# A change to a kernel

A Trainium2 kernel in Tile for eight cores. Each change is traced through the code before it is run; then its result is given, and at the end why.

## The inputs

From the reference program:

~~~python
kernel_name = 'mk_adj_ffn_d2_adj_r2_ffb9df'
~~~

The reference program's inputs, by name, type and shape, before any split over the cores:

~~~text
x: bfloat16 [2048, 128]
adj: bfloat16 [2048, 2048]
L0_gnn_W: bfloat16 [128, 128]
L0_gnn_bias: bfloat16 [128]
L0_gnn_b: bfloat16 [1]
L0_ffn_gate_w: bfloat16 [128, 16]
L0_ffn_gate_b: bfloat16 [16]
L0_ffn_w1: bfloat16 [16, 128, 256]
L0_ffn_w2: bfloat16 [16, 128, 256]
L0_ffn_w3: bfloat16 [16, 256, 128]
L1_gnn_W1: bfloat16 [64, 128]
L1_gnn_W2: bfloat16 [64, 64]
L1_gnn_W3: bfloat16 [64, 128]
L1_gnn_U1: bfloat16 [2, 128, 128]
L1_gnn_U2: bfloat16 [2, 128, 128]
L1_gnn_ln_g: bfloat16 [128]
L1_gnn_ln_b: bfloat16 [128]
L1_ffn_Wr: bfloat16 [128, 8]
L1_ffn_br: bfloat16 [8]
L1_ffn_W1: bfloat16 [8, 128, 256]
L1_ffn_b1: bfloat16 [8, 256]
L1_ffn_W2: bfloat16 [8, 256, 128]
L1_ffn_b2: bfloat16 [8, 128]
L1_ffn_gamma: bfloat16 [128]
L1_ffn_beta: bfloat16 [128]
~~~

## The kernel

This version passes the check below. Parts that the changes do not touch are left out, as marked.

~~~python
import math
from contextlib import ExitStack
import concourse.bass as bass
from concourse import mybir
from concourse.masks import make_identity
F = mybir.ActivationFunctionType
A = mybir.AluOpType
AX = mybir.AxisListType
BF = mybir.dt.bfloat16
F32 = mybir.dt.float32
PSUM = bass.MemoryType.PSUM
GROUPS = [list(range(8))]
NB = 16
ROWS = ("core_a", "core_b", "hbm")
EPS = 1e-5
TOPS = [48, 40]
SLOTS = 32
N_BISECT = 8
BIG = 2.0**30
RANGE = 2700.0
N_FULL = 10
RANGE_FULL = 20800.0
def input_shard_spec():
    return {"adj": (ROWS, None)}
def kernel(tc, ins, outs):
# ... lines 26 to 30 left out
    with es:
        const = es.enter_context(tc.tile_pool(name="const", bufs=1))
        act = es.enter_context(tc.tile_pool(name="act", bufs=1))
        wk = es.enter_context(tc.tile_pool(name="wk", bufs=2))
        sm = es.enter_context(tc.tile_pool(name="sm", bufs=3))
        s0es = ExitStack()
        es.enter_context(s0es)
        s0 = s0es.enter_context(tc.tile_pool(name="s0", bufs=1))
        pid = sy.partition_id()
        x_all = s0.tile([128, 8, 2, 128], BF, name="x_all")
# ... lines 41 to 43 left out
        x_own = act.tile([128, 2, 128], BF, name="x_own")
# ... lines 45 to 48 left out
        adj = s0.tile([128, 2, 2048], BF, name="adj")
        sy.dma_start(out=adj[:], in_=ins["adj"].rearrange("(p a) j -> p a j", a=2))
        def load(name, shape, ap, eng=sy):
            t = const.tile(shape, BF, name=name)
            eng.dma_start(out=t[:], in_=ap)
            return t
# ... lines 55 to 76 left out
        ident = const.tile([128, 128], BF, name="ident")
        make_identity(nc, ident[:])
        identf = const.tile([128, 128], F32, name="identf")
        g.tensor_copy(identf[:], ident[:])
        ones_row = const.tile([1, 256], BF, name="ones_row")
        v.memset(ones_row[:], 1.0)
        mhalf = const.tile([128, 2], F32, name="mhalf")
        v.memset(mhalf[:], -0.5)
        Ghi = const.tile([128, 128], BF, name="Ghi")
        Glo = const.tile([128, 128], BF, name="Glo")
        WT = const.tile([128, 5, 128], BF, name="WT")
        adjT = act.tile([128, NB, 2, 128], BF, name="adjT")
        x1 = act.tile([128, 2, 128], F32, name="x1")
        x2 = act.tile([128, 2, 128], F32, name="x2")
        x3 = act.tile([128, 2, 128], F32, name="x3")
        def layernorm2(src, dst_fn, tag, then=lambda a: None, st0=None):
            rs = sm.tile([128, 2], F32, name="rs_" + tag)
            mvs = []
            last = None
            for a in range(2):
                st = st0
                if a or st0 is None:
                    st = sm.tile([128, 6], F32, name=f"st_{tag}{a}")
                    v.bn_stats(st[:], src[:, a, :])
                mv = sm.tile([128, 2], F32, name=f"mv_{tag}{a}")
# ... lines 102 to 109 left out
        with ExitStack() as ph:
            p_tr = ph.enter_context(tc.tile_pool(name="p_tr", bufs=1, space=PSUM))
            p_xt = ph.enter_context(tc.tile_pool(name="p_xt", bufs=2, space=PSUM))
            p_s = ph.enter_context(tc.tile_pool(name="p_s", bufs=2, space=PSUM))
            p_acc = ph.enter_context(tc.tile_pool(name="p_acc", bufs=1, space=PSUM))
            wk0 = ph.enter_context(tc.tile_pool(name="wk0", bufs=2))
            xb = x_all[:].rearrange("p r a d -> p (r a) d")
            x0 = s0.tile([128, NB, 132], BF, name="x0")
            g.memset(x0[:, :, 128:132], 1.0)
            xn = s0.tile([128, NB, 128], BF, name="xn")
            xnT = s0.tile([128, NB, 128], BF, name="xnT")
            xno = s0.tile([128, 2, 128], BF, name="xno")
            xnoT = s0.tile([128, 256], BF, name="xnoT")
            st = s0.tile([128, 18, 6], F32, name="st_x")
            mu = s0.tile([128, 18], F32, name="mu_x")
            sq = s0.tile([128, 18], F32, name="sq_x")
            dm = s0.tile([128, 18], F32, name="dm_x")
            sd = s0.tile([128, 2, 18], F32, name="sd_x")
            rr = s0.tile([128, 2, 18], F32, name="rr_x")
            eps = const.tile([128, 1], F32, name="eps")
            v.memset(eps[:], EPS)
            b8 = const.tile([128, 1], F32, name="b8")
            xb1 = wk.tile([128, 2, 128], F32, name="xb1")
            adjr = adj[:].rearrange("q c (r p a) -> q c r a p", r=8, a=2)
            def moments():
                v.tensor_tensor(mu[:], st[:, :, 1], st[:, :, 4], A.add)
                v.tensor_tensor(dm[:], st[:, :, 1], st[:, :, 4], A.subtract)
                v.tensor_tensor(sq[:], st[:, :, 2], st[:, :, 5], A.add)
                v.scalar_tensor_tensor(dm[:], dm[:], 32.0, dm[:], A.mult, A.mult)
                v.tensor_scalar(mu[:], mu[:], 0.5, None, A.mult)
                v.tensor_tensor(sq[:], sq[:], dm[:], A.add)
                s.activation(sd[:, 0, :], sq[:], F.Sqrt)
                s.activation(sd[:, 1, :], sq[:], F.Sqrt, scale=1.0 / 128, bias=eps[:, 0:1])
                v.reciprocal(rr[:], sd[:])
            def unit(q):
                for k in range(4 * q, 4 * q + 4):
                    v.tensor_scalar(xn[:, k, :], xb[:, k, :], mu[:, k : k + 1], rr[:, 0, k : k + 1], A.subtract, A.mult)
            def normal(q, eng):
                for k in range(4 * q, 4 * q + 4):
                    eng.tensor_scalar(x0[:, k, 0:128], xb[:, k, :], mu[:, k : k + 1], rr[:, 1, k : k + 1], A.subtract, A.mult)
            def turn_adj(q, pool, name, copy):
                pt = pool.tile([128, 4, 2, 128], BF, name=name)
                for kk in range(4):
                    k = q * 4 + kk
                    for c in range(2):
                        pe.transpose(pt[:, kk, c, :], adjr[:, c, k // 2, k % 2, :], ident[:])
                return lambda: copy(adjT[:, q * 4 : q * 4 + 4], pt[:])
            def turn_x(q):
                pt = p_xt.tile([128, 4, 128], BF, name="px")
                for kk in range(4):
                    pe.transpose(pt[:, kk, :], xn[:, q * 4 + kk, :], ident[:])
                return lambda: v.tensor_copy(xnT[:, q * 4 : q * 4 + 4, :], pt[:])
            sp, ex = {}, {}
            def scores(q):
                sp[q] = p_s.tile([128, 4, 256], F32, name="sp")
                for kk in range(4):
                    pe.matmul(sp[q][:, kk, :], lhsT=xnT[:, q * 4 + kk, :], rhs=xnoT[:], start=True, stop=True)
            def weights(q):
                th = wk0.tile([128, 4, 256], F32, name="th")
                s.activation(th[:], sp[q][:], F.Tanh, scale=b8[:, 0:1])
                ex[q] = wk0.tile([128, 4, 256], BF, name="ex")
                s.activation(ex[q][:], th[:], F.Exp, scale=8.0)
            o_ps = p_acc.tile([128, 2, 132], F32, name="o_ps")
            ams = {}
            def masked(q):
                ams[q] = wk0.tile([128, 4, 2, 128], BF, name="am")
                v.tensor_tensor(
                    ams[q][:].rearrange("p k a q -> p (k a q)"),
                    ex[q][:].rearrange("p k i -> p (k i)"),
                    adjT[:, q * 4 : q * 4 + 4].rearrange("p k a q -> p (k a q)"),
                    A.mult,
                )
            def gather(q):
                am = ams[q]
                for kk in range(4):
                    k = q * 4 + kk
                    for a in range(2):
                        pe.matmul(
                            o_ps[:, a, 0:129], lhsT=am[:, kk, a, :], rhs=x0[:, k, 0:129],
                            start=(k == 0 and a == 0), stop=(k == NB - 1 and a == 1),
                        )
            g.tensor_tensor(xb1[:], x_own[:], bias0[:].unsqueeze(1).to_broadcast([128, 2, 128]), A.add)
            E_ = mybir.EngineType
            with tc.manual_schedule(engines={E_.PE, E_.DVE, E_.Activation}):
# ... lines 194 to 203 left out
                junk = sm.tile([128, 1], F32, name="junk0")
# ... lines 205 to 209 left out
                pt = p_xt.tile([128, 4, 128], BF, name="px")
# ... lines 211 to 243 left out
                pt = p_xt.tile([128, 4, 128], BF, name="px")
                pe.transpose(pt[:, 0, :], W0[:], ident[:])
                v.tensor_copy(WT[:, 0, :], pt[:, 0, :])
                junk = sm.tile([128, 1], F32, name="junk0")
# ... lines 248 to 250 left out
                spare = p_tr.tile([128, 4, 2, 128], BF, name="pt")
# ... lines 252 to 255 left out
                on = sm.tile([128, 2, 128], BF, name="on")
                onT = sm.tile([128, 2, 128], BF, name="onT")
                rz = sm.tile([128, 2], F32, name="rz")
                pw = p_s.tile([128, 2, 128], F32, name="sp")
                pts = [p_xt.tile([128, 4, 128], BF, name="px") for _ in range(2)]
# ... lines 261 to 269 left out
        with ExitStack() as ph:
            p_h = ph.enter_context(tc.tile_pool(name="p_h", bufs=2, space=PSUM))
            p_m = ph.enter_context(tc.tile_pool(name="p_m", bufs=2, space=PSUM))
            p_o = ph.enter_context(tc.tile_pool(name="p_o", bufs=1, space=PSUM))
            wk1 = ph.enter_context(tc.tile_pool(name="wk1", bufs=3))
            s1 = ph.enter_context(tc.tile_pool(name="s1", bufs=1))
            p_w = ph.enter_context(tc.tile_pool(name="p_w", bufs=1, space=PSUM))
            warm = p_w.tile([128, 512], F32, name="warm")
            some = w1[:, 0:2, :].rearrange("p e h -> p (e h)")
            def warm_up(n):
                for _ in range(n):
                    pe.matmul(warm[:], lhsT=ident[:], rhs=some, start=True, stop=True)
            lg = p_m.tile([128, 2, 16], F32, name="m")
            xl = wk.tile([128, 2, 128], BF, name="xl")
            xlT = act.tile([128, 256], BF, name="xlT")
            m8 = sm.tile([128, 2, 8], F32, name="gm8")
            gd = sm.tile([128, 2], F32, name="gd")
            gt = sm.tile([128, 2], F32, name="gt")
            Db = wk.tile([128, 2, 16], BF, name="Db")
            DA = sm.tile([128, 2, 16], F32, name="DA")
            DB = sm.tile([128, 2, 16], F32, name="DB")
            D = wk.tile([128, 2, 16], F32, name="D")
            Thi = s1.tile([64, 128], BF, name="Thi")
            Tlo = s1.tile([64, 128], BF, name="Tlo")
            h1s, sls, xss, diags = {}, {}, {}, {}
            def gate_in(e):
                h1s[e] = p_h.tile([128, 2, 256], F32, name="h1")
                for q in range(2):
                    pe.matmul(h1s[e][:, q, :], lhsT=w1[:, e, q::2], rhs=xlT[:], start=True, stop=True)
            def gate_out(e):
                sls[e] = s1.tile([128, 2, 256], BF, name=f"sl{e % 5}")
                s.activation(sls[e][:], h1s[e][:], F.Silu)
            def gate(e):
                gate_in(e)
                gate_out(e)
            def diagonals(e2):
                dg = diags[e2] = s1.tile([128, 2, 2, 128], BF, name=f"dg{e2}")
# ... lines 307 to 318 left out
            def weigh(e2, apart=False):
                if not apart:
                    ps = p_m.tile([128, 2, 256], F32, name="m")
                xss[e2] = wk1.tile([128, 2, 256], BF, name="xs")
                for ee in range(2):
                    if apart:
                        ps = p_m.tile([128, 2, 256], F32, name="m")
# ... lines 326 to 334 left out
            with tc.manual_schedule(engines={E_.PE, E_.DVE, E_.Activation}):
# ... lines 336 to 339 left out
                tps = p_h.tile([64, 128], F32, name="h2")
                pe.matmul(tps[:], lhsT=A2[:], rhs=A3[:], start=True, stop=True)
                s.copy(Thi[:], tps[:])
                ptw = p_h.tile([128, 8, 128], BF, name="h2")
# ... lines 344 to 347 left out
                pt = p_m.tile([128, 2, 128], BF, name="m")
                def turn(a):
                    pe.transpose(pt[:, a, :], xl[:, a, :], ident[:])
                    s.copy(xlT[:, a * 128 : a * 128 + 128], pt[:, a, :])
                    warm_up(1)
                layernorm2(x1, lambda a: xl[:, a, :], "f0", turn)
# ... lines 354 to 377 left out
                dT = p_w.tile([16, 2, 128], BF, name="warm")
                for a in range(2):
                    pe.transpose(dT[:, a, :], Db[:, a, :], ident[:])
                DT = s1.tile([16, 256], BF, name="DT")
                s.copy(DT[:], dT[:].rearrange("e a q -> e (a q)"))
                gate(3)
            Dd = tc.dram_tile([16, 256], BF, name="Dd")
            Dall = s1.tile([128, 8, 256], BF, name="Dall")
            sy.dma_start(out=Dd[:], in_=DT[:])
            sy.dma_start(out=Dall[:], in_=Dd[8:16].partition_broadcast(128))
            for e2 in range(4, 8):
                xss[e2] = s1.tile([128, 2, 256], BF, name=f"xs{e2}")
# ... lines 390 to 393 left out
            def expert_out(e, hd):
                for a in range(2):
                    for q in range(2):
                        pe.matmul(
                            po[:, a, :], lhsT=hd[:, q, a * 128 : a * 128 + 128], rhs=w3[:, e, q, :],
                            start=(e == 0 and q == 0 and a == 0), stop=(e == 15 and q == 1 and a == 1),
                        )
            with tc.manual_schedule(engines={E_.PE, E_.DVE, E_.Activation}):
                h2s, hds = {}, {}
                def value(e):
                    h2s[e] = p_h.tile([128, 2, 256], F32, name="h2")
                    for q in range(2):
                        pe.matmul(h2s[e][:, q, :], lhsT=w2[:, e, q::2], rhs=xss[e // 2][:, e % 2, :], start=True, stop=True)
                value(0)
                weigh(1)
                po = p_o.tile([128, 2, 128], F32, name="po")
                for e in range(16):
# ... lines 411 to 414 left out
                    hds[e] = wk1.tile([128, 2, 256], BF, name="hd")
                    v.tensor_tensor(hds[e][:], h2s[e][:], sls[e][:], A.mult)
                    if e == 6:
                        gps = p_w.tile([128, 128], F32, name="warm")
                        pe.matmul(gps[:], lhsT=A1[:], rhs=Thi[:], start=True, stop=False)
                        pe.matmul(gps[:], lhsT=A1[:], rhs=Tlo[:], start=False, stop=True)
                        s.copy(Ghi[:], gps[:])
                    if e == 8:
                        v.tensor_tensor(Glo[:], gps[:], Ghi[:], A.subtract)
# ... lines 424 to 428 left out
            junk = sm.tile([128, 1], F32, name="junk0")
            s.activation(junk[:], sls[15][:, 0, 0:1], F.Exp)
            with tc.manual_schedule(engines={E_.DVE}):
                g0_st = sm.tile([128, 6], F32, name="st_g0")
# ... lines 433 to 435 left out
        with ExitStack() as ph:
            p_f = ph.enter_context(tc.tile_pool(name="p_f", bufs=2, space=PSUM))
            s2 = ph.enter_context(tc.tile_pool(name="s2", bufs=1))
            def send(cc, n, dst, src):
                inc = cc.remote_dma_broadcast_einops(dst, src, remote_sem=cc.sems[n], repeat="R p c -> S p R c")
                cc.wait_inc(cc.sems[n], inc, acquire=[dst])
            def transpose_own(src, dst, copy):
                pt = p_f.tile([128, 2, 128], BF, name="pf")
                for a in range(2):
                    pe.transpose(pt[:, a, :], src[:, a, 0:128], ident[:])
                copy(dst[:], pt[:].rearrange("p a q -> p (a q)"))
            Wrf = const.tile([128, 8], F32, name="Wrf")
            all_d = const.tile([128, 128], BF, name="all_d")
            g.memset(all_d[:], 1.0 / 128)
            wm = p_f.tile([128, 8], F32, name="pf")
            pe.matmul(wm[:], lhsT=all_d[:], rhs=Wr[:], start=True, stop=True)
            wms = sm.tile([128, 8], F32, name="wms")
            s.copy(wms[:], wm[:])
            ones_col = const.tile([128, 1], BF, name="ones_col")
            v.memset(ones_col[:], 1.0)
            zeros = const.tile([128, max(TOPS)], F32, name="zeros")
            v.memset(zeros[:], 0.0)
            before = const.tile([128, 128], BF, name="before")
# ... lines 459 to 465 left out
            slot_of = const.tile([128, 4, SLOTS], F32, name="slot_of")
            g.iota(slot_of[:], pattern=[[0, 4], [1, SLOTS]], base=0, channel_multiplier=-1, allow_small_or_imprecise_dtypes=True)
            quarters = const.tile([128, 4, SLOTS], F32, name="quarters")
            g.memset(quarters[:], 0.0)
            for q in range(4):
                g.affine_select(
                    out=quarters[:], in_=quarters[:], compare_op=A.not_equal, fill=BIG, base=-SLOTS * q,
                    pattern=[[0, 4], [-1, SLOTS]], channel_multiplier=1,
                )
            minus = const.tile([3, 1], BF, name="minus")
            g.memset(minus[:], -BIG)
            ends = const.tile([128, N_BISECT, 2], F32, name="ends")
# ... lines 478 to 482 left out
            Xo = [act.tile([128, 264], BF, name=f"Xo{k}") for k in range(2)]
            Xfo = [act.tile([128, 264], BF, name=f"Xfo{k}") for k in range(2)]
            XoT = [act.tile([128, 256], BF, name=f"XoT{k}") for k in range(2)]
            XfT = [act.tile([128, 256], BF, name=f"XfT{k}") for k in range(2)]
            Xg0 = s2.tile([128, 8, 264], BF, name="Xg0")
            Xfg = s2.tile([128, 8, 264], BF, name="Xfg")
            XTg = [s2.tile([128, 2, 8, 128], BF, name=f"XTg{k}") for k in range(2)]
            XU = s2.tile([128, NB, 132], BF, name="XU")
            hh0 = s2.tile([128, 2, 128], F32, name="hh0")
            hh = s2.tile([128, 2, 128], F32, name="hh")
            def r3(t):
                return t[:].rearrange("p (a c) -> p a c", a=2)
            for t in Xo[:1] + Xfo[:1]:
                g.memset(r3(t)[:, :, 128:132], 1.0)
            PTs = [s2.tile([128, 256], BF, name=f"PT{k}") for k in range(2)]
            def flip(step, a):
                pt = p_f.tile([128, 128], BF, name="pf")
                pe.transpose(pt[:], r3(Xo[step])[:, a, 0:128], ident[:])
                s.copy(XoT[step][:, a * 128 : a * 128 + 128], pt[:])
            def project(step, a):
                c = slice(a * 128, a * 128 + 128)
                pp = p_f.tile([128, 128], F32, name="pf")
                pe.matmul(pp[:], lhsT=Ghi[:], rhs=XoT[step][:, c], start=True, stop=False)
                pe.matmul(pp[:], lhsT=Glo[:], rhs=XoT[step][:, c], start=False, stop=True)
                s.copy(PTs[step][:, c], pp[:])
            rdeg = act.tile([128, 2], F32, name="rdeg")
            def propagate_f(step, src_g, src_own):
# ... lines 510 to 512 left out
                def piece(a, k4):
                    def run():
                        if k4 == 0:
                            pf[a] = p_f.tile([128, 132], F32, name="pf")
                            pe.matmul(pf[a][:, 0:129], lhsT=ident[:], rhs=so[:, a, 0:129], start=True, stop=False)
                        for k in range(4 * k4, 4 * k4 + 4):
                            pe.matmul(pf[a][:, 0:129], lhsT=adjT[:, k, a, :], rhs=sg[:, k, 0:129], start=False, stop=(k == NB - 1))
                        if k4 == 3 and step:
                            scaled(a)
                    return run
                def scaled(a):
                    if step == 0:
                        v.reciprocal(rdeg[:, a : a + 1], pf[a][:, 128:129])
                    s.activation(r3(Xfo[step])[:, a, 0:128], pf[a][:, 0:128], F.Copy, scale=rdeg[:, a : a + 1])
                return [piece(a, k4) for a in range(2) for k4 in range(4)] + [
                    lambda a=a: scaled(a) for a in range(2) if step == 0
                ] + [
                    lambda: transpose_own(r3(Xfo[step]), XfT[step], s.copy)
                ]
            def run(*lists):
                for n in range(max(map(len, lists))):
                    for one in lists:
                        if n < len(one):
                            one[n]()
            LOWEST = 0.1 / 0.9 / 2048 * (1.0 - 2.0**-9)
            def bisection(n_steps, span, goal, mass, out_, tag):
                t = [sm.tile([128, 1], F32, name="ts" + tag)]
                def one(k):
# ... lines 541 to 543 left out
                    up = sm.tile([128, 1], F32, name="up" + tag)
                    F_k = [None]
                    def weigh():
                        F_k[0] = mass(t[0][:, 0:1])
                    def decide():
                        v.tensor_scalar(up[:], F_k[0], goal, c * (r - 1.0 / r), A.is_ge, A.mult)
                    def move():
                        told = t[0]
                        t[0] = out_ if last else sm.tile([128, 1], F32, name="t" + tag)
                        v.scalar_tensor_tensor(t[0][:], up[:], c / r, told[:], A.add, A.mult)
# ... lines 554 to 557 left out
            def bisection_q(goal, goal_row, Ec, place_m, out_, keep, tag):
                t = [sm.tile([128, 1], F32, name="ts" + tag)]
                m = [None]
                def start():
                    v.tensor_scalar(t[0][:], goal, LOWEST * math.sqrt(RANGE), None, A.mult)
                def weigh(k):
                    lh = sm.tile([128, 2], F32, name="lh" + tag)
                    g.tensor_tensor(lh[:], t[0][:, 0:1].to_broadcast([128, 2]), ends[:, k, :], A.mult)
                    if k + 1 == N_BISECT:
                        g.tensor_tensor(lh[:], lh[:], keep[:], A.mult)
                    m[0] = (place_m(), lh)
                    pe.matmul(m[0][0][:], lhsT=goal_row[:], rhs=minus[:], start=True, stop=False)
                    Fk = sm.tile([128, 1], F32, name="Fk" + tag)
                    scratch = wk.tile([128, 512], BF, name="sc" + tag)
                    v.scalar_tensor_tensor(scratch[:], Ec[:], t[0][:, 0:1], Ec[:], A.is_gt, A.mult, accum_out=Fk[:])
                    m[0] += (Fk,)
                def total():
                    pe.matmul(m[0][0][:], lhsT=quarters[:].rearrange("p q s -> p (q s)"), rhs=m[0][2][:], start=False, stop=True)
                def move(k):
                    t[0] = out_ if k + 1 == N_BISECT else sm.tile([128, 1], F32, name="t" + tag)
                    mm, lh, _ = m[0]
                    v.tensor_scalar(t[0][:], mm[:, 0:1], lh[:, 0:1], lh[:, 1:2], A.max, A.min)
                return start, weigh, move, total
            def attention(step, xg, finale, early, side, before_apply, search):
                TOP = TOPS[step]
                xt = XTg[step][:].rearrange("d a r c -> d (a r c)")
                PT = PTs[step]
                ET = s2.tile([128, 2, NB, 128], BF, name="ET")
                Es = [s2.tile([128, 2048], BF, name=f"E{a}") for a in range(2)]
                Z, T, c32, srt, nm, zz, t, tfb, good, parts, Ez, PR, T3 = ([None, None] for _ in range(13))
                flag = sm.tile([1, 1], mybir.dt.int32, name="flag")
                Mi = {(a, h): wk.tile([128, 1024], BF, name=f"Mi{a}{h}") for a in range(2) for h in range(2)}
                def warm_up(to, n):
                    for _ in range(n):
                        pe.matmul(to[:], lhsT=ident[:], rhs=Es[0][:, 0:512], start=True, stop=True)
                keep = [s2.tile([128, 2], F32, name=f"keep{a}") for a in range(2)] if search else None
                tb = [s2.tile([128, 128], BF, name=f"tb{a}") for a in range(2)] if search else None
                def mark(a, h):
                    if search:
                        v.tensor_tensor(
                            Mi[a, h][:].rearrange("p (k q) -> p k q", k=8), ET[:, a, 8 * h : 8 * h + 8, :],
                            tb[a][:].unsqueeze(1).to_broadcast([128, 8, 128]), A.is_ge,
                        )
                        return
                    v.tensor_scalar(Mi[a, h][:], Es[a][:, h * 1024 : h * 1024 + 1024], t[a][:, 0:1], None, A.is_gt)
                def sort(a):
                    srt[a] = sm.tile([128, TOP + 1], F32, name=f"srt{a}")
                    rest = [c32[a][:].rearrange("p k e -> p (k e)")]
                    def top(q):
                        v.max(srt[a][:, 8 * q : 8 * q + 8], rest[0])
                    def drop(q):
                        left = wk.tile([128, 128], F32, name=f"left{a}")
                        v.match_replace(left[:], srt[a][:, 8 * q : 8 * q + 8], rest[0], -3e38)
                        rest[0] = left[:]
# ... lines 612 to 617 left out
                def settle(a, e):
                    pre = sm.tile([128, TOP + 1], F32, name=f"pre{a}")
                    up = sm.tile([128, TOP], F32, name=f"upto{a}")
                    low = sm.tile([128, 1], F32, name=f"low{a}")
                    full = sm.tile([128, 1], F32, name=f"full{a}")
                    good[a] = sm.tile([128, 1], BF, name=f"good{a}")
                    t[a] = sm.tile([128, 1], BF if search else F32, name=f"t{a}{step}")
                    def scan():
                        v.memset(pre[:, 0:1], 0.0)
                        v.tensor_tensor_scan(pre[:, 1:], e[:, 0:TOP], zeros[:, 0:TOP], 0.0, A.add, A.add)
                    def count():
                        v.scalar_tensor_tensor(good[a][:], low[:], e[:, TOP : TOP + 1], full[:], A.is_gt, A.mult)
# ... lines 630 to 637 left out
                def totals(a):
                    return [
                        lambda: v.tensor_reduce(Z[a][:], zz[a][:], AX.X, A.add),
                        lambda: v.tensor_scalar(T[a][:], Z[a][:], 0.9, None, A.mult),
                    ]
# ... lines 643 to 646 left out
                with tc.tile_pool(name=f"p_S{step}", bufs=6, space=PSUM, reuse_waits="tile") as p_S:
                    for a in range(2):
                        c32[a] = sm.tile([128, NB, 8], F32, name=f"c32{a}")
                        tfb[a] = sm.tile([128, 1], F32, name=f"tfb{a}")
                        nm[a] = sm.tile([128, 1], F32, name=f"nm{a}")
                        zz[a] = sm.tile([128, 4], F32, name=f"zz{a}")
                        Z[a] = sm.tile([128, 1], F32, name=f"Z{a}")
                        T[a] = sm.tile([128, 1], F32, name=f"T{a}")
                        parts[a] = []
                        for c0 in range(0, 2048, 512):
                            pool, name = (p_f, "pf") if a and c0 >= 1024 else (p_S, "S")
                            sp = pool.tile([128, 512], F32, name=name)
# ... lines 659 to 666 left out
                        for n, (sp, c0) in enumerate(parts[a]):
                            s.activation(Es[a][:, c0 : c0 + 512], sp[:], F.Exp, bias=nm[a][:, 0:1], accum_out=zz[a][:, n : n + 1])
                    turned = {}
                    def turn_E(a, h):
                        pt = turned[a, h] = p_S.tile([128, 8, 128], BF, name="S")
                        for kk in range(8):
                            k = h * 8 + kk
                            pe.transpose(pt[:, kk, :], Es[a][:, k * 128 : k * 128 + 128], ident[:])
                    def keep_E(a, h):
                        s.copy(ET[:, a, h * 8 : h * 8 + 8, :], turned[a, h][:])
                    turn_E(0, 0)
                    turn_E(0, 1)
                    if not search:
                        warm_up(p_S.tile([128, 512], F32, name="S"), 4)
# ... lines 681 to 689 left out
                    for a in range(2):
                        Ez[a] = sm.tile([128, TOP + 1], BF, name=f"e{a}")
# ... lines 692 to 701 left out
                p_C = p_Cs.enter_context(tc.tile_pool(name=f"p_C{step}", bufs=1, space=PSUM, reuse_waits="tile"))
                if search:
                    bank = {"fb": 1, "m0": 5, "m1": 0, "ec0": 4, "ec1": 2, "x": 3}
                else:
                    bank = {"fb": 5, "x": 2, "t00": 0, "t01": 1, "t10": 3, "t11": 4}
                def turn_mark(a, h):
                    for kk in range(8):
                        pe.transpose(mts[a, h][:, kk, :], Mi[a, h][:, kk * 128 : kk * 128 + 128], ident[:])
                def p_tile(shape, name):
                    return p_C.tile(shape, F32, name=name, offset=2048 * bank[name])
                fb = p_tile([1, 2], "fb")
                ec = [None, None]
                X = [None, None]
                def place(a):
                    if search:
                        X[a] = p_tile([128, 1], f"m{a}")
                        pe.matmul(X[a][:], lhsT=before[:], rhs=good[a][:], start=True, stop=True)
                def count_good(a):
                    pe.matmul(fb[:, a : a + 1], lhsT=good[a][:], rhs=ones_col[:], start=True, stop=True)
                def slots(a):
                    v.tensor_scalar(PZ[a][:, 3 * SLOTS : 4 * SLOTS], slot_of[:, 0, :], X[a][:, 0:1], None, A.is_equal)
                def slots_q(a):
                    PR[a] = s2.tile([128, 4, SLOTS], BF, name=f"PR{a}")
                    v.tensor_scalar(PR[a][:], slot_of[:], X[a][:, 0:1], None, A.is_equal)
                def split_T(a):
                    T3[a] = sm.tile([128, 3], BF, name=f"T3{a}")
                    rest = sm.tile([128, 2], F32, name=f"Tr{a}")
                    g.tensor_copy(T3[a][:, 0:1], T[a][:])
                    g.tensor_tensor(rest[:, 0:1], T[a][:], T3[a][:, 0:1], A.subtract)
                    g.tensor_copy(T3[a][:, 1:2], rest[:, 0:1])
                    g.tensor_tensor(rest[:, 1:2], rest[:, 0:1], T3[a][:, 1:2], A.subtract)
                    g.tensor_copy(T3[a][:, 2:3], rest[:, 1:2])
# ... lines 734 to 742 left out
                if search:
                    for a in range(2):
                        slots(a)
                v.tensor_reduce(flag[:], fb[:], AX.X, A.min)
                if search:
                    for a in range(2):
                        slots_q(a)
                    ph2.close()
                else:
                    mts = {(a, h): p_C.tile([128, 8, 128], BF, name=f"t{a}{h}", offset=2048 * bank[f"t{a}{h}"]) for a in range(2) for h in range(2)}
# ... lines 753 to 762 left out
                with tc.If(rv < (128 - SLOTS if search else 128)):
                    for a in range(2):
                        def mass(thr, a=a):
                            Fk = sm.tile([128, 1], F32, name="Fkx")
                            scratch = wk.tile([128, 2048], BF, name="scratch")
                            v.scalar_tensor_tensor(scratch[:], Es[a][:], thr, Es[a][:], A.is_gt, A.mult, accum_out=Fk[:])
                            return Fk[:]
                        for steps in bisection(N_FULL, RANGE_FULL, T[a][:, 0:1], mass, tfb[a], "x"):
# ... lines 771 to 783 left out
                with tc.manual_schedule(engines={mybir.EngineType.PE, mybir.EngineType.DVE} | ({mybir.EngineType.Activation} if search else set())):
                    if search:
                        tc_, PT32, Ec, chain = {}, {}, {}, {}
                        for a in range(2):
                            ec[a] = p_tile([128, 512], f"ec{a}")
                            for q in range(4):
                                pe.matmul(
                                    ec[a][:], lhsT=PZ[a][:, (3 - q) * SLOTS : (7 - q) * SLOTS], rhs=Es[a][:, q * 512 : q * 512 + 512],
                                    start=(q == 0), stop=(q == 3),
                                )
                            m = p_tile([128, 129], f"m{a}")
                            PRa = PR[a][:].rearrange("p q s -> p (q s)")
                            for q in range(3):
                                pe.matmul(m[:, 128:129], lhsT=PRa, rhs=T3[a][:, q : q + 1], start=(q == 0), stop=(q == 2))
                            pe.matmul(m[0:3, 0:128], lhsT=T3[a][:], rhs=PRa, start=True, stop=True)
                            goal_row = sm.tile([3, 128], BF, name=f"gr{a}")
                            Ec[a] = s2.tile([128, 512], BF, name=f"Ec{a}")
                            s.copy(Ec[a][:], ec[a][:])
                            s.copy(goal_row[:], m[0:3, 0:128])
                            tc_[a] = sm.tile([128, 1], BF, name=f"tce{a}")
                            chain[a] = bisection_q(m[:, 128:129], goal_row, Ec[a], lambda a=a: p_tile([128, 1], f"m{a}"), tc_[a], keep[a], f"c{a}")
                        chain[0][0]()
                        chain[0][1](0)
                        chain[1][0]()
                        def slots_T(a):
                            m = p_C.tile([SLOTS, 128], BF, name="x", offset=2048 * bank["x"])
                            pe.transpose(m[:], PR[a][:, 0, :], ident[:])
                            PT32[a] = sm.tile([SLOTS, 128], BF, name=f"PT32{a}")
                            s.copy(PT32[a][:], m[:])
                        early(Ez[1])
                        left = [lambda a=a: slots_T(a) for a in range(2)] + list(side[ahead:])
                        rows = []
                        for n in range(N_BISECT):
                            if n + 2 == N_BISECT:
                                for a in range(2):
                                    rows.append(p_tile([128, 128], f"ec{a}"))
                                    pe.matmul(rows[a][:], lhsT=t[a][:, 0:1].to_broadcast([128, 128]), rhs=ident[:], start=True, stop=False)
                            for a in range(2):
# ... lines 822 to 832 left out
                        for a in range(2):
                            m = rows[a]
                            pe.matmul(m[:], lhsT=tc_[a][0:SLOTS, 0:1].to_broadcast([SLOTS, 128]), rhs=PT32[a][:], start=False, stop=True)
                            s.copy(tb[a][:], m[:])
                with ExitStack() as phb:
                    if search:
                        p_Cs.close()
                        p_B = phb.enter_context(tc.tile_pool(name="p_B", bufs=2, space=PSUM, reuse_waits="tile"))
                        mts = {}
                    acc = {}
                    def half(a, h):
                        mark(a, h)
                        mts[a, h] = Mi[a, h][:].rearrange("p (k q) -> p k q", k=8)
                    def apply(a, b0, b1):
                        if b0 == 0:
                            acc[a] = p_B.tile([128, 132], F32, name="m") if search else p_tile([128, 132], ("x", "fb")[a])
                        h = b0 // 8
                        n = b1 - b0
                        AT = wk.tile([128, n, 128], BF, name=f"ATg{b0}" if n < 8 else "AT")
                        (g if search and a and h else v).tensor_tensor(AT[:, 0:n], mts[a, h][:, b0 - 8 * h : b1 - 8 * h], ET[:, a, b0:b1], A.mult)
                        for k in range(b0, b1):
                            pe.matmul(acc[a][:, 0:129], lhsT=AT[:, k - b0, :], rhs=xg(k), start=(k == 0), stop=(k == NB - 1))
                    def close(a):
                        dn = sm.tile([128, 1], F32, name=f"dn{a}")
                        return [
                            lambda: v.scalar_tensor_tensor(dn[:], Z[a][:], 1e-12, acc[a][:, 128:129], A.mult, A.max),
                            lambda: v.reciprocal(dn[:], dn[:]),
                        ] + finale(a, acc[a], dn)
# ... lines 861 to 894 left out
            ) as cc:
                def away(a):
                    flip(0, a)
                    send(cc, a, XTg[0][:, a], XoT[0][:, a * 128 : a * 128 + 128])
                with tc.manual_schedule(engines={E_.PE, E_.DVE, E_.Activation}):
# ... lines 900 to 903 left out
                    pp = p_f.tile([128, 512], F32, name="pf")
                    for n in range(3):
                        pe.matmul(pp[:], lhsT=ident[:], rhs=adjT[:, 0:2].rearrange("p k a q -> p (k a q)"), start=True, stop=True)
            with tc.issue_after(normed.ins):
                g.memset(XU[:, :, 128:132], 1.0)
                x2b = s2.tile([128, 2, 128], F32, name="x2b")
                g.tensor_tensor(x2b[:], x2[:], lnb[:].unsqueeze(1).to_broadcast([128, 2, 128]), A.add)
                f1r = s2.tile([128, 8, 256], BF, name="f1r")
# ... lines 912 to 917 left out
                PZ = [s2.tile([128, 7 * SLOTS], BF, name=f"PZ{a}") for a in range(2)]
                for a in range(2):
                    g.memset(PZ[a][:], 0.0)
            ccx = []
            next_es = ExitStack()
            def store_next(a, acc, dn):
                def put():
                    v.tensor_scalar(r3(Xo[1])[:, a, 0:128], acc[:, 0:128], dn[:, 0:1], None, A.mult)
                def turn():
                    flip(1, a)
                    send(ccx[0], a, XTg[1][:, a], XoT[1][:, a * 128 : a * 128 + 128])
                return [put, turn, lambda: project(1, a)]
            def send_f():
                with tc.collective(replica_groups=GROUPS, shared_outs=[Xfg[:]], sems=1) as cc:
                    send(cc, 0, Xfg[:], Xfo[0][:])
            def open_next():
                ccx.append(next_es.enter_context(tc.collective(
                    replica_groups=GROUPS, shared_outs=[XTg[1][:, 0], XTg[1][:, 1]], sems=2
                )))
# ... lines 937 to 943 left out
            x3_st = [sm.tile([128, 6], F32, name=f"x3st{a}") for a in range(2)]
            x3_mv = [sm.tile([128, 2], F32, name=f"x3mv{a}") for a in range(2)]
            x3_rs = [sm.tile([128, 1], F32, name=f"x3rs{a}") for a in range(2)]
            X4 = act.tile([128, 2, 128], BF, name="X4")
            g.memset(X4[:, :, 0:1], 1.0)
            X4T = act.tile([128, 256], BF, name="X4T")
            xr = act.tile([128, 2, 128], F32, name="xr")
            x3b = act.tile([128, 2, 128], F32, name="x3b")
            cm = act.tile([128, 1], F32, name="cm")
            def store_h(a, acc, dn):
                st = sm.tile([128, 6], F32, name=f"hst{a}")
                mv = sm.tile([128, 2], F32, name=f"hmv{a}")
                rs = sm.tile([128, 1], F32, name=f"hrs{a}")
                cg = sm.tile([128, 128], F32, name=f"hcg{a}")
                def power(dst, var):
                    v.tensor_scalar(dst, var, EPS, None, A.add)
                    g.tensor_tensor(dst, dst, mhalf[:, 0:1], A.pow)
                def second():
                    power(x3_rs[a][:, 0:1], x3_mv[a][:, 1:2])
                def sums():
                    if not pm:
                        pm.append(p_f.tile([128, 1], F32, name="pf"))
                    r = x3_rs[a]
                    pe.matmul(pm[0][:], lhsT=x3[:, a, :], rhs=r[:, 0:1], start=(a == 0), stop=(a == 1))
                    if a:
                        v.tensor_copy(cm[:], pm[0][:])
                    v.tensor_scalar(X4[:, a, 1:128], x3[:, a, 1:128], x3_mv[a][:, 0:1], r[:, 0:1], A.subtract, A.mult)
                    if not a:
                        keep = p_f.tile([128, 512], F32, name="pf")
                        for n in range(2):
                            pe.matmul(keep[:], lhsT=ident[:], rhs=some2, start=True, stop=True)
# ... lines 975 to 987 left out
            def xu_group(q):
                def run():
                    px = p_f.tile([128, 4, 128], F32, name="pf")
                    for kk in range(4):
                        k = 4 * q + kk
                        pe.matmul(px[:, kk, :], lhsT=XTg[1][:, k // 8, k % 8, :], rhs=WT[:, 4, :], start=True, stop=True)
                    s.copy(XU[:, 4 * q : 4 * q + 4, 0:128], px[:])
                return run
            def early_terms(a):
                def run():
                    pz = p_f.tile([128, 128], F32, name="pf")
                    terms = [(XfT[0], 1), (XoT[1], 3), (XfT[1], 2)]
                    for n, (t, w) in enumerate(terms):
                        pe.matmul(pz[:], lhsT=t[:, a * 128 : a * 128 + 128], rhs=WT[:, w, :], start=(n == 0), stop=(n == 2))
                    zs = wk.tile([128, 128], F32, name="zs")
                    s.copy(zs[:], pz[:])
                    g.tensor_tensor(hh0[:, a, :], zs[:], r3(Xo[0])[:, a, 0:128], A.add)
                return run
            side = propagate_f(1, Xfg, Xfo[0]) + [xu_group(q) for q in range(4)] + [early_terms(a) for a in range(2)]
            def early1(last_exp):
                junk = sm.tile([128, 8], F32, name="junk")
                s.activation(junk[:], last_exp[:, 0:8], F.Gelu)
# ... lines 1010 to 1013 left out
            pt = p_f.tile([128, 2, 128], BF, name="pf")
            for a in range(2):
                pe.transpose(pt[:, a, :], X4[:, a, :], ident[:])
                s.copy(X4T[:, a * 128 : a * 128 + 128], pt[:, a, :])
        with ExitStack() as ph:
            p_h = ph.enter_context(tc.tile_pool(name="p_h3", bufs=4, space=PSUM))
            p_m = ph.enter_context(tc.tile_pool(name="p_m3", bufs=2, space=PSUM))
            p_y = ph.enter_context(tc.tile_pool(name="p_y", bufs=1, space=PSUM))
            s3 = ph.enter_context(tc.tile_pool(name="s3", bufs=1))
            brf = const.tile([1, 8], F32, name="brf")
            v.tensor_copy(brf[:], br[:])
            ones_f = const.tile([1, 128], F32, name="ones_f")
            v.memset(ones_f[:], 1.0)
            tie = const.tile([128, 8], F32, name="tie")
            for e in range(8):
                g.memset(tie[:, e : e + 1], -3e-8 * e)
            cmg = s3.tile([128, 8, 1], F32, name="cmg")
# ... lines 1031 to 1034 left out
            def exp_of(u, scale, tag):
                th = sm.tile([128, 8], F32, name="th" + tag)
                s.activation(th[:], u, F.Tanh, scale=scale)
                den = sm.tile([128, 8], F32, name="den" + tag)
                v.tensor_scalar(den[:], th[:], -1.0, 1.0, A.mult, A.add)
                v.reciprocal(den[:], den[:])
                ex = sm.tile([128, 8], F32, name="ex" + tag)
                su = sm.tile([128, 1], F32, name="su" + tag)
                v.scalar_tensor_tensor(ex[:], th[:], 1.0, den[:], A.add, A.mult, accum_out=su[:])
                v.reciprocal(su[:], su[:])
                return ex, su
            hg = s3.tile([128, 8, 2, 256], BF, name="hg")
            def hidden(e):
                h1 = p_h.tile([128, 2, 256], F32, name="h")
                for q in range(2):
                    pe.matmul(h1[:, q, :], lhsT=F1[:, e, q::2], rhs=X4T[:], start=True, stop=True)
                s.activation(hg[:, e, :, :], h1[:], F.Gelu)
            cmean = sm.tile([128, 1], F32, name="cmean")
            u = sm.tile([128, 8], F32, name="u")
            rw = sm.tile([128, 8], F32, name="rw")
            key = sm.tile([128, 8], F32, name="key")
            k8 = sm.tile([128, 8], F32, name="k8")
            mx = sm.tile([128, 8], F32, name="mx")
            CAP = 320.0 / 2048
            which = sm.tile([128, 8], mybir.dt.uint32, name="which")
            w_top = sm.tile([128, 2], F32, name="w_top")
            with tc.manual_schedule(engines={mybir.EngineType.PE, mybir.EngineType.Activation, mybir.EngineType.DVE}):
                pl = p_m.tile([128, 8], F32, name="m")
# ... lines 1063 to 1072 left out
                top = sm.tile([128, 1], F32, name="top")
                v.tensor_scalar(top[:], su[:], CAP, None, A.min)
                v.tensor_tensor(key[:], rw[:], tie[:], A.add)
                u2 = sm.tile([128, 8], F32, name="u2")
# ... lines 1077 to 1082 left out
                e8 = sm.tile([128, 8], F32, name="e8")
                v.max(e8[:], ex[:])
                less = sm.tile([128, 1], F32, name="less")
                v.tensor_scalar(less[:], e8[:, 1:2], 1.0, su[:, 0:1], A.subtract, A.mult)
                th = sm.tile([128, 1], F32, name="th3")
                s.activation(th[:], less[:], F.Tanh, scale=0.5)
                keep = p_h.tile([128, 512], F32, name="h")
# ... lines 1090 to 1093 left out
                py = [p_y.tile([128, 2, 128], F32, name=f"py{a}") for a in range(2)]
# ... lines 1095 to 1107 left out
                yo = s3.tile([128, 2, 128], F32, name="yo")
                fin = s3.tile([128, 2, 128], BF, name="fin")
                fing = s3.tile([128, 2, 8, 128], BF, name="fing")
                def finish(a, away):
                    st = sm.tile([128, 6], F32, name=f"yst{a}")
                    mv = sm.tile([128, 2], F32, name=f"ymv{a}")
                    rs = sm.tile([128, 1], F32, name=f"yrs{a}")
                    cg = sm.tile([128, 128], F32, name=f"ycg{a}")
                    def power():
                        v.tensor_scalar(rs[:], mv[:, 1:2], EPS, None, A.add)
                        g.tensor_tensor(rs[:], rs[:], mhalf[:, 0:1], A.pow)
# ... lines 1119 to 1129 left out
                    def away(a):
                        inc = cc.remote_dma_broadcast_einops(fing[:, a], fin[:, a, :], remote_sem=cc.sems[a], repeat="R p c -> S p R c")
                        cc.wait_inc(cc.sems[a], inc, acquire=[fing[:, a]])
# ... lines 1133 to 1139 left out
~~~

## The check

Each version is built for the chip and then run in the instruction-level simulator with its race detector on. The run must end, and the outputs must be finite and agree with the reference within bounds. A version can fail by a data race, a semaphore race, a deadlock, NaN or inf, wrong values, a read of memory that it has not written, or a refusal by the build. The simulator fills memory that was never written with NaN and refuses most reads of bytes that still belong to an earlier tile. Tile gives a tile its slot at its first write; tiles of one tag take their slots in the order in which the code first writes them, while other ready work may be reordered; a deadlock over slots is found when the kernel is built.

## Change 1, to the kernel above

~~~diff
--- before.py
+++ after.py
@@ -710,7 +710,6 @@
                 def p_tile(shape, name):
                     return p_C.tile(shape, F32, name=name, offset=2048 * bank[name])
                 fb = p_tile([1, 2], "fb")
-                ec = [None, None]
                 X = [None, None]
                 def place(a):
                     if search:
@@ -785,20 +784,21 @@
                     if search:
                         tc_, PT32, Ec, chain = {}, {}, {}, {}
                         for a in range(2):
-                            ec[a] = p_tile([128, 512], f"ec{a}")
-                            for q in range(4):
-                                pe.matmul(
-                                    ec[a][:], lhsT=PZ[a][:, (3 - q) * SLOTS : (7 - q) * SLOTS], rhs=Es[a][:, q * 512 : q * 512 + 512],
-                                    start=(q == 0), stop=(q == 3),
-                                )
+                            Ec[a] = s2.tile([128, 512], BF, name=f"Ec{a}")
+                            for c in (0, 256):
+                                ec = p_C.tile([128, 256], F32, name=f"ec{a}{c}", offset=2048 * bank[f"ec{a}"] + 4 * c)
+                                for q in range(4):
+                                    pe.matmul(
+                                        ec[:], lhsT=PZ[a][:, (3 - q) * SLOTS : (7 - q) * SLOTS],
+                                        rhs=Es[a][:, q * 512 + c : q * 512 + c + 256], start=(q == 0), stop=(q == 3),
+                                    )
+                                s.copy(Ec[a][:, c : c + 256], ec[:])
                             m = p_tile([128, 129], f"m{a}")
                             PRa = PR[a][:].rearrange("p q s -> p (q s)")
                             for q in range(3):
                                 pe.matmul(m[:, 128:129], lhsT=PRa, rhs=T3[a][:, q : q + 1], start=(q == 0), stop=(q == 2))
                             pe.matmul(m[0:3, 0:128], lhsT=T3[a][:], rhs=PRa, start=True, stop=True)
                             goal_row = sm.tile([3, 128], BF, name=f"gr{a}")
-                            Ec[a] = s2.tile([128, 512], BF, name=f"Ec{a}")
-                            s.copy(Ec[a][:], ec[a][:])
                             s.copy(goal_row[:], m[0:3, 0:128])
                             tc_[a] = sm.tile([128, 1], BF, name=f"tce{a}")
                             chain[a] = bisection_q(m[:, 128:129], goal_row, Ec[a], lambda a=a: p_tile([128, 1], f"m{a}"), tc_[a], keep[a], f"c{a}")
~~~

### Trace

1. The hunks in order.
   - Hunk 1 removes `ec = [None, None]`, a Python list in `attention`. No memory is touched.
   - Hunk 2a moves the `tile()` call of `Ec[a]` (pool `s2`, [128, 512] BF) in front of the matmuls.
   - Hunk 2b replaces one PSUM tile `ec{a}`, [128, 512] F32, with two tiles [128, 256] F32 named `ec{a}0` and `ec{a}256`. Their offset is `2048 * bank[f"ec{a}"] + 4 * c`. Four matmuls of 512 columns become two groups of four matmuls of 256 columns.
   - Hunk 2c replaces the single `s.copy(Ec[a][:], ec[a][:])`, formerly after the `m` matmuls, with a copy of each half straight after its group.

2. Is `ec` still needed as a list? The old writer is `ec[a] = p_tile([128, 512], f"ec{a}")` and the old printed readers are the matmul and the copy, all in hunk 2. `rows` uses its own list and `p_tile([128, 128], f"ec{a}")`, for which only the dictionary key matters, and `bank` still holds `"ec0": 4` and `"ec1": 2`. Lines 822 to 832 are left out and are not guessed at. On the printed lines no reader is left without a writer, and the new plain name `ec` is assigned before each use.

3. Are the indices right? For c=0, q=0 the rhs is Es columns 0:256. For c=0, q=3 it is 1536:1792. For c=256, q=0 it is 256:512, and for c=256, q=3 it is 1792:2048. The old rhs for q was q*512 : q*512+512, so the two halves cover it exactly. The weights `PZ[a][:, (3 - q) * SLOTS : (7 - q) * SLOTS]` run from 96:224 (q=0) to 0:128 (q=3), 128 columns each, unchanged. `Ec[a][:, c : c + 256]` receives the matching half, and both halves are written before the `Ec[:]` read in `weigh`. The values are those of the old code, if nothing collides.

4. Are the operands legal? The output is 256 fp32 = 1024 bytes per partition. With a=0 the halves are at 8192..9216 and 9216..10240, both inside bank 4 of the pool. With a=1 they are at 4096..5120 and 5120..6144, inside bank 2. No matmul crosses a bank, every offset is a multiple of 4, and ScalarE may read PSUM. Whether the builder rounds a [128, 256] tile up to a whole bank when `offset=` is given is not visible. All the printed offsets before the change were whole banks, so a refusal of a half-bank offset stays possible.

5. Does the second group's `start=True` spoil the first? The Trainium skill's PSUM page says that a first matmul clears the written-bits over the whole 2 KiB bank on the quadrants it writes, and leaves the data. Group c=0 has had its q=3 matmul (`stop=(q == 3)`) before group c=256 issues q=0, and matmuls complete in program order on this engine. No later matmul accumulates into the c=0 columns, so clearing their bits loses nothing. The four matmuls of c=256 then find their bits clear at q=0 and set from q=1. Accumulation is sound.

6. What runs next to the first copy? The block is under `tc.manual_schedule` with PE and Activation in its set. For a=0 the PE sequence is four matmuls to 8192..9216, then four matmuls to 9216..10240, then the `m0` matmuls. The Activation sequence is the copy of 8192..9216, the copy of 9216..10240, then `goal_row`. The first copy needs the fourth PE matmul. The fifth PE matmul needs `PZ[0]` and `Es[0]`, which matmuls one to four already used, so no operand holds it back.
   In the old code the reader came after all four matmuls of its single tile, and nothing else wrote bank 4 until `rows`.

7. What would hold matmul five until the first copy has finished? The tile `ec0256` is a separate tile from `ec00`, under another name. The data dependence of matmul five does not name `ec00`, and the copy does not name `ec0256`. Their bytes are disjoint: 8192..9216 against 9216..10240. Byte overlap of slots therefore gives no wait. Same-bank serialization between two engines works within one tensor, and separate tensors are normally safe because the allocator gives them disjoint banks. Here the explicit `+ 4 * c` places two tiles in one bank, and so sets that protection aside. A wait remains only if the pool rounds each tile up to 2048 bytes: then `ec0256` would cover 9216..11264, overlap the padded `ec00`, and wait for its release after the copy.

8. What follows without that wait? PE writes bank 4 on all four quadrants while ScalarE reads bank 4 on all four quadrants. The PSUM page states that a TensorE write and a ScalarE read in one bank and quadrant raise a collision even at disjoint columns, and that the readers mostly get wrong data. The four matmuls of 256 columns follow back to back, so the overlap with the copy is not a narrow window. For a=1 the same pattern occurs in bank 2.

9. The remaining neighbours. The second copy of a=0 reads bank 4 while PE is at `m0` in bank 5, which is another bank. `rows[a]` in bank `ec{a}` is written at n=6. The printed chain is: Ec copies, the DVE `accum_out=Fk`, then `total` with `rhs=m[0][2]`, which PE must wait for in earlier rounds. That chain orders `rows` behind both copies if the left-out loop body issues those totals in order. Even with padding, `ec0256` would reach into bank 5 only while the earlier `X[0]` tile has its reads (`slots`, `slots_q`) behind it. The `m0` tile would then wait for a copy that precedes `goal_row` on Activation. No cycle arises in either reading.

10. Weighing. Indices, accumulation and the moved `Ec` tile hold. The first fault met is the copy of `ec00` against the matmuls into `ec0256`: same bank, two engines, two tensors, and no printed line that orders them. Bank rounding in the pool would close it and give a pass with PE merely waiting; a refusal of the half-bank offset is a lesser possibility. The forecast is a PSUM bank conflict reported as a race.

Verdict before the run: it fails with a data race (chance of passing: 38 in 100).

### Result

The version was refused by the build.

~~~text
AssertionError: offset=9216 for "ec0256" in pool "p_C1" must be at least 0 and a multiple of 2048, the PSUM bank size
~~~

## Trying a fix

The build names tile "ec0256" in pool "p_C1" and its offset 9216, and demands a multiple of 2048, the PSUM bank size. Step 4 only left this refusal possible. For a=0, `bank["ec0"]` is 4, so `2048 * bank[f"ec{a}"] + 4 * c` gives 8192 at c=0 and 8192 + 1024 = 9216 at c=256. For a=1 the same line gives 4096 and then 5120, the same slip. The added `+ 4 * c` set it off. A repair has to place only whole banks and still keep PE's second half off the bank while ScalarE copies the first. One `p_tile([128, 512], f"ec{a}")` with column slices supplies both, since Tile serializes two engines on one bank within a tensor.

~~~diff
--- before.py
+++ after.py
@@ -786,12 +786,12 @@
                         for a in range(2):
                             Ec[a] = s2.tile([128, 512], BF, name=f"Ec{a}")
+                            ec = p_tile([128, 512], f"ec{a}")
                             for c in (0, 256):
-                                ec = p_C.tile([128, 256], F32, name=f"ec{a}{c}", offset=2048 * bank[f"ec{a}"] + 4 * c)
                                 for q in range(4):
                                     pe.matmul(
-                                        ec[:], lhsT=PZ[a][:, (3 - q) * SLOTS : (7 - q) * SLOTS],
+                                        ec[:, c : c + 256], lhsT=PZ[a][:, (3 - q) * SLOTS : (7 - q) * SLOTS],
                                         rhs=Es[a][:, q * 512 + c : q * 512 + c + 256], start=(q == 0), stop=(q == 3),
                                     )
-                                s.copy(Ec[a][:, c : c + 256], ec[:])
+                                s.copy(Ec[a][:, c : c + 256], ec[:, c : c + 256])
                             m = p_tile([128, 129], f"m{a}")
                             PRa = PR[a][:].rearrange("p q s -> p (q s)")
~~~

The offsets become 8192 and 4096, both whole banks. The second half's first matmul waits for the first copy, so clearing the bank's written-bits loses nothing, and `turn(a)` already alternates transposes and copies on one tile `pt` in this way. The new wait of PE on Activation closes no cycle, because that copy needs only earlier matmuls. The remaining risk is a left-out use of the removed list `ec`, or a hidden ordering fault; both look small. Chance of passing: 88 in 100.

The patched version passed the check.

The pass confirms that whole-bank placement clears the refusal and that left-out lines do not miss the list `ec`; the patched version was not run on a chip. The patch cures the fault and keeps the copies by halves. It gives up the separate tiles and any overlap of the second half's matmuls with the first copy. No run tested the copy slices or the bank wait alone, so the wait rests on Tile's rule for one tensor. That wait is not why clearing the written-bits loses nothing, as the try put it: the first half's group is complete by then, and a clear leaves the data in place, as step 5 says.

## Why change 1 failed

The rule that decides the case comes from the message: a tile placed by offset in this PSUM pool must start on a bank boundary. Before the change, `p_tile` protected these lines, because `offset=2048 * bank[name]` can only give whole banks, and so does the same factor in the `t{a}{h}` tiles.

The trace in hindsight. Step 4 came to the deciding place and let it go. It tested the halves for staying inside one bank and for "a multiple of 4", and left a refusal as "possible"; step 10 called it "a lesser possibility". Yet it had itself noted that all the printed offsets before the change were whole banks, and the factor 2048 in `p_tile` pointed the same way. The order of weighing was also wrong: a refused placement comes before any instruction runs, so it ranks ahead of a collision. Step 10 was therefore false in calling the copy of `ec00` against the matmuls into `ec0256` the first fault met, and the verdict of a data race was false with it.

Steps 6 to 8 followed two tiles that share a bank. No run shows that collision, since the failing version was never built. In the patched version the halves do share a bank, but as slices of one tensor, where Tile keeps PE and Activation apart. Step 7's padded `ec0256` and step 9's reading of it reaching into bank 5 fall with the refused offset. Step 10's claim that bank rounding would give a pass falls too, because rounding the size does not move the start.

To carry over. When a change places a PSUM tile by an explicit `offset=`, compute each offset and check that it is at least 0 and a multiple of 2048 before weighing any race.
